# A change to a kernel

A Trainium2 kernel in raw Bass. Each change is traced through the code before it is run; then its result is given, and at the end why.

## The inputs

From the reference program:

~~~python
kernel_name = 'mk_gps_d2_gnn_r8_e6cf32'
~~~

The reference program's inputs, by name, type and shape:

~~~text
x: float32 [1250, 512]
src: int32 [41250]
dst: int32 [41250]
L0_gnn_Ws_self: float32 [3, 512, 512]
L0_gnn_Ws_neigh: float32 [3, 512, 512]
L0_gnn_bs: float32 [3, 512]
L0_mix_Wq: float32 [512, 512]
L0_mix_Wkv: float32 [1024, 512]
L0_ffn_ln_g: float32 [512]
L0_ffn_ln_b: float32 [512]
L0_ffn_Wq: float32 [512, 512]
L0_ffn_Wk: float32 [512, 512]
L0_ffn_Wv: float32 [512, 512]
L0_ffn_Wo: float32 [512, 512]
L0_ffn_qn_g: float32 [64]
L0_ffn_kn_g: float32 [64]
L0_ffn_gate_W: float32 [512, 8]
L0_ffn_gate_b: float32 [8]
L0_ffn_W1: float32 [8, 512, 256]
L0_ffn_b1: float32 [8, 256]
L0_ffn_W2: float32 [8, 256, 512]
L0_ffn_b2: float32 [8, 512]
L1_gnn_weight: float32 [512, 512]
L1_mix_W_in: float32 [512, 512]
L1_mix_b_in: float32 [512]
L1_mix_Wq: float32 [64, 32]
L1_mix_Wk: float32 [64, 32]
L1_mix_Wv: float32 [64, 64]
L1_mix_W_out: float32 [512, 512]
L1_mix_b_out: float32 [512]
L1_ffn_router_w: float32 [512, 8]
L1_ffn_w1: float32 [8, 512, 256]
L1_ffn_b1: float32 [8, 256]
L1_ffn_w2: float32 [8, 256, 512]
L1_ffn_b2: float32 [8, 512]
~~~

## The kernel

This version passes the check below. Parts that the changes do not touch are left out, as marked.

~~~python
from contextlib import ExitStack
import numpy as np
import concourse.bass as bass
from concourse import mybir
F32 = mybir.dt.float32
F32R = mybir.dt.float32r
BF16 = mybir.dt.bfloat16
I32 = mybir.dt.int32
I16 = mybir.dt.int16
ALU = mybir.AluOpType
ACT = mybir.ActivationFunctionType
AX = mybir.AxisListType
N = 1250
D = 512
P = 125
T = N // P
# ... lines 17 to 29 left out
class Chip:
    def __init__(self, nc, ctx):
        def sb(name, shape, dt):
            return ctx.enter_context(nc.sbuf_tensor(name, shape, dt))
# ... lines 34 to 38 left out
        self.ident = sb("ident", [128, 128], F32)
# ... lines 40 to 47 left out
        self.ps = ctx.enter_context(nc.psum_tensor("ps", [128, 8, 512], F32))
    def semaphore(self, name):
# ... lines 50 to 57 left out
class Edges:
    def __init__(self, nc, ctx):
        def sb(name, shape, dt):
            return ctx.enter_context(nc.sbuf_tensor(name, shape, dt))
# ... lines 62 to 75 left out
def stage_codes(c, m, x, src, dst):
# ... lines 77 to 80 left out
    wbase, low, high, meets = (m.marks[:, k, :] for k in range(4))
    marks = m.marks[:, 4:6, :].rearrange("p a w -> p (a w)")
    ends = m.few[0:2 * WINDOWS, 5:6]
    last, first, rows, before, bases, ones = (m.line[:, k, :] for k in range(6))
    loaded_x, loaded_e, const, iota, step, turned, maxed = map(c.semaphore, (
# ... lines 86 to 89 left out
    with nc.Block() as block:
        @block.sync
        def _(sp):
            sp.dma_start(m.ends[:, 0, :], src.rearrange("(s e) -> s e", s=SUPERS)).then_inc(loaded_e, 16)
            sp.dma_start(m.ends[:, 1, :], dst.rearrange("(s e) -> s e", s=SUPERS)).then_inc(loaded_e, 16)
            sp.dma_start(c.x[0:P], x.rearrange("(t p) d -> p t d", p=P)).then_inc(loaded_x, 16)
            sp.wait_ge(loaded_x, 16)
        @block.gpsimd
        def _(pool):
            nc.gpsimd.memset(c.ident[:], 0.0).then_inc(const, 1)
# ... lines 100 to 113 left out
        def _(v):
# ... lines 115 to 133 left out
            v.wait_ge(turned, 6)
# ... lines 135 to 137 left out
            v.wait_ge(turned, 7)
            nc.vector.tensor_reduce(ends, c.ps[0:2 * WINDOWS, 6, 0:SUPERS], AX.X, ALU.max).then_inc(maxed, 1)
            link(nc.vector.memset(ones, 1.0))
            v.wait_ge(turned, 8)
# ... lines 142 to 156 left out
        def _(pe):
            pe.wait_ge(const, 5)
            for k in range(6):
                pe.wait_ge(step, LOCAL if k < 3 else CODE)
                of = (local if k < 3 else code).rearrange("p (j e) -> p j e", j=SUB)
                nc.tensor.transpose(c.ps[0:P, k, 0:SUPERS], of[:, k % 3, :], c.ident[0:SUPERS, 0:SUPERS]).then_inc(turned, 1)
            pe.wait_ge(step, MARKS)
            nc.tensor.transpose(c.ps[0:2 * WINDOWS, 6, 0:SUPERS], marks, c.ident[0:SUPERS, 0:SUPERS]).then_inc(turned, 1)
            pe.wait_ge(maxed, 1)
            nc.tensor.transpose(c.ps[0:1, 7, 0:2 * WINDOWS], ends, c.ident[0:2 * WINDOWS, 0:2 * WINDOWS]).then_inc(turned, 1)
NORMAL_AT = 12
def stage_adjacency(c, m, nat):
    nc = c.nc
    minus_mean, squares, inverse, shift = (c.small[0:P, k:k + T] for k in range(0, 4 * T, T))
    hot, used, window_done, window_free, local_pool, local_act, squared, kept, moments, inverted = map(c.semaphore, (
        "hot", "used", "window_done", "window_free", "local_pool", "local_act", "squared", "kept", "moments", "inverted"))
    def bounds(engine, w):
        both = engine.value_load(m.bounds[0:1, 0, w:w + 1], min_val=0, max_val=512 * CHUNKS - 1)
        made = engine.value_load(m.bounds[0:1, 1, w:w + 1], min_val=0, max_val=(CHUNKS + PAD) * (WINDOWS + 1))
        return (engine.snap(both >> 9).with_bounds(min_val=0, max_val=CHUNKS - SUB), engine.snap(both & 511).with_bounds(min_val=SUB, max_val=CHUNKS + PAD), made)
    with nc.Block() as block:
        @block.gpsimd
        def _(pool):
            for k in range(CHUNKS + PAD):
                if k % 6:
                    nc.gpsimd.tensor_scalar(m.local_hot[:, k, :], m.iota[:, 0:P], m.lcol[:, k:k + 1], None,
                                            ALU.is_equal).then_inc(local_pool, 2 if k % 6 == 1 else 1)
        @block.vector
        def _(v):
            for w in range(WINDOWS):
                first, end, made = bounds(v, w)
                with v.Fori(first, end, STRIDE * SUB) as r:
                    for j in range(STRIDE * SUB):
                        v.wait_ge(used, made + r + (j + 1))
                        nc.vector.tensor_scalar(m.code_hot[:, j, :], m.iota[:], m.gcol[:, bass.ds(r + j, 1)],
                                                float(-W * w), ALU.subtract, ALU.is_equal).then_inc(hot, 1)
# ... lines 193 to 219 left out
        def _(act):
# ... lines 221 to 236 left out
            nc.scalar.activation(squares, squares, ACT.Sqrt, scale=1.0 / D, bias=c.eps[0:P, :]).then_inc(moments, 2)
            for w in range(WINDOWS):
# ... lines 239 to 241 left out
                nc.scalar.activation(m.counts[:, w % 3],
                                     c.ps[0:P, w % 8, 0:W].rearrange("p (d t) -> p t d", t=T),
                                     ACT.Copy).then_inc(window_free, 1)
# ... lines 245 to 250 left out
        def _(sp):
            for w in range(WINDOWS):
                sp.wait_ge(window_free, w + 1)
                if w:
                    sp.wait_ge(kept, 16 * w)
                sp.dma_start(c.adj[0:P, :, w * (W // T):(w + 1) * (W // T)].bitcast(F32), m.counts[:, w % 3]).then_inc(kept, 16)
            sp.wait_ge(kept, 16 * WINDOWS)
def load_all(block, loads, loaded):
    @block.sync
    def _(sp):
        for to, of in loads:
            sp.dma_start(to, of).then_inc(loaded, 16)
        if loads:
            sp.wait_ge(loaded, 16 * len(loads))
# ... lines 265 to 270 left out
def stage_layernorm(c, nat, to, gains=None, loads=(), twice=False, taken=False):
# ... lines 272 to 276 left out
    with ExitStack() as s:
        stats_done, moments, shifted, rooted, inverted, loaded, normal, made, copied, low_done, scaled = map(c.semaphore, (
            "stats_done", "moments", "shifted", "rooted", "inverted", "loaded", "normal", "made", "copied", "low_done", "scaled"))
        block = s.enter_context(nc.Block())
# ... lines 281 to 283 left out
        def _(act):
# ... lines 285 to 289 left out
            for g, (t0, n, k) in enumerate(tiles):
                act.wait_ge(made, g + 1)
                here, ps = to[0][:, k, t0 * P:(t0 + n) * P], c.ps[:, g % 8, 0:n * P]
                if gains is None:
                    nc.scalar.activation(here, ps, ACT.Copy).then_inc(copied, 1)
# ... lines 295 to 297 left out
        def _(pe):
            for g, (t0, n, k) in enumerate(tiles):
                pe.wait_ge(normal, t0 + n)
                if g >= 8:
                    pe.wait_ge(copied if len(to) == 1 else low_done, g - 7)
                for j in range(n):
                    ins = nc.tensor.transpose(c.ps[:, g % 8, j * P:(j + 1) * P], nat[0:P, t0 + j, 128 * k:128 * k + 128],
                                              c.ident[0:P, 0:P])
                ins.then_inc(made, 1)
        @block.vector
        def _(v):
# ... lines 309 to 330 left out
            for t in range(T):
                nc.vector.tensor_scalar(nat[0:P, t, :], of[0:P, t, :], mv[:, t, 0:1], inverse[:, t:t + 1],
                                        ALU.subtract, ALU.mult).then_inc(normal, 1)
            if len(to) == 2:
                for g, (t0, n, k) in enumerate(tiles):
                    v.wait_ge(copied, g + 1)
                    cols = slice(t0 * P, (t0 + n) * P)
                    nc.vector.tensor_tensor(to[1][:, k, cols], c.ps[:, g % 8, 0:n * P], to[0][:, k, cols].bitcast(F32),
                                            ALU.subtract).then_inc(low_done, 1)
def tiles_on_tensor(c, tiles, loads=(), only_vector=False):
    nc = c.nc
    with ExitStack() as s:
        made, scalar_out, vector_out, scalar_step, vector_step, loaded = map(c.semaphore, (
            "made", "scalar_out", "vector_out", "scalar_step", "vector_step", "loaded"))
        block = s.enter_context(nc.Block())
        @block.sync
        def _(sp):
            for to, of in loads:
                sp.dma_start(to, of).then_inc(loaded, 16)
            if loads:
                sp.wait_ge(loaded, 16 * len(loads))
# ... lines 352 to 368 left out
        def copies(engine, first, step, out):
# ... lines 370 to 374 left out
            for g in range(first, len(tiles), 1 if only_vector else 2):
                engine.wait_ge(made, g + 1)
                rows, cols, _, copy = tiles[g]
                copy(engine, c.ps[0:rows, g % 8, 0:cols], link).then_inc(out, 1)
        if not only_vector:
            @block.scalar
            def _(act):
                copies(act, 0, scalar_step, scalar_out)
        @block.vector
        def _(v):
            copies(v, 0 if only_vector else 1, vector_step, vector_out)
def is_scalar(engine):
    return engine.engine == mybir.EngineType.Activation
def copy_to(to):
    def copy(e, ps, link):
        return e.activation(to, ps, ACT.Copy) if is_scalar(e) else e.tensor_copy(to, ps)
    return copy
# ... lines 392 to 397 left out
def turned_product(w, of, rows, copy, kc=KC):
# ... lines 399 to 406 left out
def stage_degrees(c, nat, loads):
# ... lines 408 to 410 left out
    with ExitStack() as s:
        v_done, p_done, most_done, loaded, made, copied = map(c.semaphore, ("v_done", "p_done", "most_done", "loaded", "made", "copied"))
        tiles = [(t0, n, k) for t0, n in QUERIES for k in range(KC)]
        block = s.enter_context(nc.Block())
        load_all(block, loads, loaded)
        @block.scalar
        def _(act):
            for g, (t0, n, k) in enumerate(tiles):
                act.wait_ge(made, g + 1)
                nc.scalar.activation(c.xt[:, k, t0 * P:(t0 + n) * P], c.ps[:, 6 + g % 2, 0:n * P], ACT.Copy).then_inc(copied, 1)
# ... lines 421 to 496 left out
        def _(pool):
            for ap in aps:
                nc.gpsimd.memset(ap, value)
def stage_linear_quotients(c, qt, kv, tmp):
# ... lines 501 to 503 left out
    with ExitStack() as s:
        made, step, quotient, added = map(c.semaphore, ("made", "step", "quotient", "added"))
        block = s.enter_context(nc.Block())
        @block.tensor
        def _(pe):
            for t in range(T):
                if t >= 4:
                    pe.wait_ge(quotient, t - 3)
                for p in range(4):
                    ins = nc.tensor.matmul(banks[t % 4][:, p // 2, p % 2, :], qt[:, p, t * P:t * P + P], kv[:, p, :],
                                           start=True, stop=True)
                ins.then_inc(made, 1)
        @block.vector
        def _(v):
            link = chain(v, step)
            for t in range(T):
# ... lines 520 to 523 left out
                if t >= 4:
                    v.wait_ge(added, t - 3)
# ... lines 526 to 531 left out
        def _(pool):
            for t in range(T):
                pool.wait_ge(quotient, t + 1)
                x = c.x[0:P, t, :]
                nc.gpsimd.tensor_tensor(x, x, tmp[0:P, t % 4, :], ALU.add).then_inc(added, 1)
def stage_elu(c, tiles, tmp):
    nc = c.nc
    with ExitStack() as s:
        made, low, exped, out = map(c.semaphore, ("made", "low", "exped", "out"))
        block = s.enter_context(nc.Block())
        @block.tensor
        def _(pe):
            for g, (rows, cols, parts, _) in enumerate(tiles):
                if g >= 8:
                    pe.wait_ge(out, g - 7)
                for k, (l, r) in enumerate(parts):
                    ins = nc.tensor.matmul(c.ps[0:rows, g % 8, 0:cols], l, r, start=(k == 0), stop=(k == len(parts) - 1))
                ins.then_inc(made, 1)
        @block.scalar
        def _(act):
            for g, (rows, cols, _, to) in enumerate(tiles):
                act.wait_ge(low, g + 1)
                t = tmp[0:rows, g % 4, 0:cols]
                nc.scalar.activation(t, t, ACT.Exp).then_inc(exped, 1)
        @block.vector
        def _(v):
            for g in range(len(tiles) + 2):
                if g < len(tiles):
                    rows, cols, _, to = tiles[g]
# ... lines 561 to 563 left out
                    nc.vector.tensor_scalar(tmp[0:rows, g % 4, 0:cols], c.ps[0:rows, g % 8, 0:cols], 0.0, None,
                                            ALU.min).then_inc(low, 1)
                if g >= 2:
                    rows, cols, _, to = tiles[g - 2]
                    v.wait_ge(exped, g - 1)
                    nc.vector.scalar_tensor_tensor(to, c.ps[0:rows, (g - 2) % 8, 0:cols], 0.0,
                                                   tmp[0:rows, (g - 2) % 4, 0:cols], ALU.max, ALU.add).then_inc(out, 1)
def counted_sum(nc, ps, counts, parts, flip, exact, before=()):
# ... lines 572 to 575 left out
        ins = nc.tensor.matmul(ps, as_type(l), as_type(r), start=(k == 0), stop=(k == len(pairs) - 1))
# ... lines 577 to 583 left out
def stage_aggregate(c, of_t, to_t, u, b, w, loads, first):
# ... lines 585 to 587 left out
    with ExitStack() as s:
        made, mult, added, out, loaded, degrees = map(c.semaphore, ("made", "mult", "added", "out", "loaded", "degrees"))
        block = s.enter_context(nc.Block())
# ... lines 591 to 605 left out
        def _(v):
# ... lines 607 to 612 left out
            for g, (m, c0, n) in enumerate(tiles):
# ... lines 614 to 622 left out
                nc.vector.tensor_tensor(t, t, c.ps[:, 2 * (g % 4) + 1, 0:n], ALU.add).then_inc(added, 1)
        @block.scalar
        def _(act):
            if first:
                act.wait_ge(degrees, 3)
                nc.scalar.activation(c.out_n[0:P, :], c.out_n[0:P, :], ACT.Sqrt).then_inc(degrees, 1)
            for g, (m, c0, n) in enumerate(tiles):
                act.wait_ge(added, g + 1)
                nc.scalar.activation(to_t[:, m, c0:c0 + n], scratch[:, g % 2, 0:n], ACT.Relu,
                                     bias=b[:, m:m + 1]).then_inc(out, 1)
def stage_aggregate_natural(c, of_t, u, b_all, w):
    nc = c.nc
    with ExitStack() as s:
        made, step, out, taken = map(c.semaphore, ("made", "step", "out", "taken"))
        block = s.enter_context(nc.Block())
# ... lines 638 to 664 left out
def stage_split_product(c, of_t, w, u, scale=None, loads=()):
    nc = c.nc
    with ExitStack() as s:
        made, high, low, scaled, loaded = map(c.semaphore, ("made", "high", "low", "scaled", "loaded"))
        block = s.enter_context(nc.Block())
        load_all(block, loads, loaded)
        @block.tensor
        def _(pe):
            for t in range(T):
                if t >= 8:
                    pe.wait_ge(low, t - 7)
                for k in range(KC):
                    ins = nc.tensor.matmul(c.ps[0:P, t % 8, :], of_t[:, k, t * P:t * P + P], w[:, k, :], start=(k == 0),
                                           stop=(k == KC - 1))
                ins.then_inc(made, 1)
        @block.scalar
        def _(act):
            for t in range(T):
                act.wait_ge(made, t + 1)
                if scale is None:
                    nc.scalar.activation(u[0:P, 0, t, :], c.ps[0:P, t % 8, :], ACT.Copy).then_inc(high, 1)
                else:
                    value = c.scratch[0:P, t % 2, :]
                    if t >= 2:
                        act.wait_ge(low, t - 1)
                    nc.scalar.activation(value, c.ps[0:P, t % 8, :], ACT.Copy, scale=scale[:, t:t + 1]).then_inc(scaled, 1)
                    act.wait_ge(scaled, t + 1)
                    nc.scalar.activation(u[0:P, 0, t, :], value, ACT.Copy).then_inc(high, 1)
        @block.vector
        def _(v):
            for t in range(T):
                v.wait_ge(high, t + 1)
                value = c.ps[0:P, t % 8, :] if scale is None else c.scratch[0:P, t % 2, :]
                nc.vector.tensor_tensor(u[0:P, 1, t, :], value, u[0:P, 0, t, :].bitcast(F32), ALU.subtract).then_inc(low, 1)
def stage_turn_counts(c, rev, staged):
# ... lines 700 to 703 left out
    with ExitStack() as s:
        made, scalar_out, vector_out, placed0, placed1, placed2, placed3 = map(c.semaphore, (
            "made", "scalar_out", "vector_out", "placed0", "placed1", "placed2", "placed3"))
        placed = (placed0, placed1, placed2, placed3)
        block = s.enter_context(nc.Block())
        @block.tensor
        def _(pe):
            for g, (i, t0, n) in enumerate(tiles):
                if g >= 8:
                    pe.wait_ge(vector_out if g % 2 else scalar_out, (g - 8) // 2 + 1)
                for k in range(n):
                    ins = nc.tensor.transpose(c.ps[0:P, g % 8, k * P:(k + 1) * P], adj[:, t0 + k, P * i:P * i + P],
                                              c.ident[0:P, 0:P])
                ins.then_inc(made, 1)
        @block.scalar
        def _(act):
            for g in range(0, len(tiles), 2):
                n = tiles[g][2] * P
                act.wait_ge(made, g + 1)
                if g >= 4:
                    act.wait_ge(placed[g % 4], 16 * (g // 4))
                nc.scalar.activation(staged[:, g % 4, 0:n], c.ps[0:P, g % 8, 0:n], ACT.Copy).then_inc(scalar_out, 1)
        @block.vector
        def _(v):
            for g in range(1, len(tiles), 2):
                n = tiles[g][2] * P
                v.wait_ge(made, g + 1)
                if g >= 4:
                    v.wait_ge(placed[g % 4], 16 * (g // 4))
                nc.vector.tensor_copy(staged[:, g % 4, 0:n], c.ps[0:P, g % 8, 0:n]).then_inc(vector_out, 1)
        @block.sync
        def _(sp):
            for g, (i, t0, n) in enumerate(tiles):
                sp.wait_ge(vector_out if g % 2 else scalar_out, g // 2 + 1)
                sp.dma_start(rev[:, i, t0 * P:(t0 + n) * P].bitcast(F32), staged[:, g % 4, 0:n * P]).then_inc(placed[g % 4], 16)
            for k in range(4):
                sp.wait_ge(placed[k], 16 * uses[k])
def stage_graph_product(c, rev, u):
    nc = c.nc
    with ExitStack() as s:
        made, step, out = map(c.semaphore, ("made", "step", "out"))
        block = s.enter_context(nc.Block())
        @block.tensor
        def _(pe):
            def program(exact):
                for g in range(T):
                    if g >= 8:
                        pe.wait_ge(out, g - 7)
                    own = [(c.ident_r[:, 0:P], u[0:P, part, g, :]) for part in range(2)]
                    counted_sum(nc, c.ps[0:P, g % 8, :], [rev[:, t, g * P:g * P + P] for t in range(T)],
                                [[u[0:P, part, t, :] for t in range(T)] for part in range(2)], False, exact, own).then_inc(made, 1)
            by_counts(c, pe, program)
        @block.vector
        def _(v):
            for g in range(T):
                v.wait_ge(made, g + 1)
                if g >= 2:
                    v.wait_ge(out, g - 1)
                value = c.scratch[0:P, g % 2, :]
                nc.vector.tensor_scalar(value, c.ps[0:P, g % 8, :], c.out_n[0:P, g:g + 1], 0.0, ALU.mult,
                                        ALU.max).then_inc(step, 1)
                v.wait_ge(step, g + 1)
                x = c.x[0:P, g, :]
                nc.vector.tensor_tensor(x, x, value, ALU.add).then_inc(out, 1)
# ... lines 768 to 775 left out
QUERIES = [(0, 4), (4, 4), (8, 2)]
def stage_attention_constants(c, m, kg, loads):
    nc = c.nc
    with ExitStack() as s:
        zeroed, loaded = (c.semaphore(n) for n in ("zeroed", "loaded"))
        block = s.enter_context(nc.Block())
        load_all(block, loads, loaded)
        @block.gpsimd
        def _(pool):
            nc.gpsimd.memset(m.blockones, 0.0).then_inc(zeroed, 1)
            nc.gpsimd.memset(m.mask_n, 0.0).then_inc(zeroed, 1)
            nc.gpsimd.memset(m.mask_t, 0.0).then_inc(zeroed, 1)
            pool.wait_ge(zeroed, 3)
# ... lines 789 to 795 left out
        def _(v):
            nc.vector.tensor_copy(m.identb, c.ident[0:P, 0:P])
            v.wait_ge(zeroed, 3)
            nc.vector.memset(m.blockones[0:64, 0:64], 1.0)
            nc.vector.memset(m.blockones[64:128, 64:128], 1.0)
            nc.vector.tensor_copy(m.one, c.ones[0:P, 0:2])
            nc.vector.tensor_scalar(kg, kg, 8.0, None, ALU.mult)
            for par in range(2):
                nc.vector.tensor_scalar(m.ops[64:65, par, 3, :], c.ones[64:65, 0:1].to_broadcast([1, N]), -1.0, None,
                                        ALU.mult)
class Attention:
    def __init__(self, nc, ctx):
        def sb(name, shape, dt=F32):
            return ctx.enter_context(nc.sbuf_tensor("attention_" + name, shape, dt))
        self.ops = sb("ops", [128, 2, 4, N], F32R)
        self.split = sb("split", [128, 2, 2, N], F32R)
# ... lines 812 to 840 left out
def stage_attention(c, m, vh, gains, wq, wk, ot):
    nc = c.nc
    with ExitStack() as s:
        (loaded, projected, taken, squared, summed, rooted, inverted, united, high, low, placed0, placed1, scored, maxed,
         peaked, diag, rowed, levelled, turned, exped, weighed, divided, sides, high0, high1) = map(c.semaphore, (
# ... lines 846 to 849 left out
        block = s.enter_context(nc.Block())
        def rows(h):
# ... lines 852 to 861 left out
        def _(sp):
            def load(p):
                for to, of in m.loads(p, wk, wq):
                    sp.dma_start(to, of).then_inc(loaded, 16)
            def place(h):
                if h >= 2:
                    sp.wait_ge(weighed, STEPS * (h - 1))
                r, o = rows(h), m.ops[:, h % 2]
                for to, z in ((o[0:64, 1], 0), (o[0:64, 2], 1)):
                    sp.wait_ge(high, 6 * (h // 2) + 3 * (z + 1))
                    sp.dma_start(to.bitcast(F32), m.split[r, z, 0, :].bitcast(F32)).then_inc(high_placed[h % 2], 16)
                sp.wait_ge(low, 6 * (h // 2 + 1))
                for to, z, part in ((o[0:64, 0], 1, 0), (o[64:128, 0], 1, 1), (o[64:128, 1], 0, 0), (o[0:64, 3], 0, 1)):
                    sp.dma_start(to.bitcast(F32), m.split[r, z, part, :].bitcast(F32)).then_inc(placed[h % 2], 16)
            load(1)
            for h in range(HEADS):
                place(h)
                if h % 2 == 0 and 2 <= h // 2 + 1 < PAIRS:
                    sp.wait_ge(projected, 6 * (h // 2))
                    load(h // 2 + 1)
            for par in range(2):
                sp.wait_ge(placed[par], 64 * PAIRS)
                sp.wait_ge(high_placed[par], 32 * PAIRS)
        @block.tensor
        def _(pe):
# ... lines 887 to 934 left out
            def turned_scores(at):
# ... lines 936 to 951 left out
                ins.then_inc(turned, 1)
# ... lines 953 to 990 left out
        def _(act):
            def square(p, j):
# ... lines 993 to 997 left out
                if 6 * p + j >= 2:
                    act.wait_ge(low, 6 * p + j - 1)
                nc.scalar.activation(m.unit[j % 2][:, 0:n], c.ps[:, raw_bank(p, j), 0:n], ACT.Copy).then_inc(taken, 1)
# ... lines 1001 to 1005 left out
            def take_high(p, j):
# ... lines 1007 to 1012 left out
                nc.scalar.activation(m.split[:, z, 0, c0:c0 + n], m.unit[j % 2][:, 0:n], ACT.Copy).then_inc(high, 1)
            def level(h, b):
# ... lines 1015 to 1018 left out
                nc.scalar.activation(m.ops[64:65, h % 2, 2, c0:c0 + n], c.ps[0:1, 4 + (h + b) % 2, 0:n],
                                     ACT.Copy).then_inc(levelled, 1)
            def exp(at):
                q, i0, ni, j = TURNS[at % STEPS]
                w = (i0 + ni) * P - max(i0, j) * P
                act.wait_ge(turned, at + 1)
# ... lines 1025 to 1053 left out
        def _(v):
# ... lines 1055 to 1064 left out
            def take_low(p, j):
                z, c0, n = tiles[j]
                v.wait_ge(high, 6 * p + j + 1)
# ... lines 1068 to 1071 left out
                nc.vector.tensor_tensor(m.split[:, z, 1, c0:c0 + n], m.unit[j % 2][:, 0:n], m.split[:, z, 0, c0:c0 + n].bitcast(F32),
                                        ALU.subtract).then_inc(low, 1)
# ... lines 1074 to 1123 left out
def stage_gate(c, logits, coef):
# ... lines 1125 to 1127 left out
    with ExitStack() as s:
        step, exped = (c.semaphore(n) for n in ("step", "exped"))
        block = s.enter_context(nc.Block())
        @block.vector
        def _(v):
            link = chain(v, step)
            link(nc.vector.tensor_reduce(red[:, 0, :], logits, AX.X, ALU.max))
            link(nc.vector.tensor_tensor(coef, logits, red[:, 0, :].unsqueeze(2).to_broadcast(s8), ALU.subtract))
            v.wait_ge(exped, 1)
            link(nc.vector.tensor_reduce(red[:, 1, :], coef, AX.X, ALU.add))
            link(nc.vector.reciprocal(red[:, 2, :], red[:, 1, :]))
            link(nc.vector.tensor_tensor(coef, coef, red[:, 2, :].unsqueeze(2).to_broadcast(s8), ALU.mult))
        @block.scalar
        def _(act):
            act.wait_ge(step, 2)
            nc.scalar.activation(coef, coef, ACT.Exp).then_inc(exped, 1)
CAPACITY = 512
def stage_route(c, logits, coef, work):
# ... lines 1146 to 1148 left out
    expert, left, same, key, one, two, both, slots, keep, spare = (f[:, k] for k in range(10))
# ... lines 1150 to 1153 left out
    with ExitStack() as s:
        consts, step, counted, exped = map(c.semaphore, ("consts", "step", "counted", "exped"))
        block = s.enter_context(nc.Block())
        @block.gpsimd
        def _(pool):
            nc.gpsimd.iota(expert, [[0, T], [1, 8]], base=0, channel_multiplier=0,
                           allow_small_or_imprecise_dtypes=True).then_inc(consts, 1)
            nc.gpsimd.memset(upper, 1.0).then_inc(consts, 1)
            pool.wait_ge(consts, 2)
            nc.gpsimd.affine_select(out=upper, in_=upper, compare_op=ALU.is_gt, fill=0.0, base=0,
                                    pattern=[[1, P]], channel_multiplier=-1).then_inc(consts, 1)
# ... lines 1165 to 1196 left out
        def _(act):
            act.wait_ge(step, 5 + 3 + 5 + 2)
            nc.scalar.activation(e, d, ACT.Exp).then_inc(exped, 1)
        @block.tensor
        def _(pe):
            pe.wait_ge(step, 5 + 3 + 5 + 1)
            flat = both.rearrange("p t e -> p (t e)")
            nc.tensor.matmul(c.ps[0:P, 0, 0:80], upper, flat, start=True, stop=True)
            nc.tensor.matmul(c.ps[0:P, 1, 0:80], c.ones[0:P, 0:P], flat, start=True, stop=True).then_inc(counted, 1)
class Experts:
# ... lines 1207 to 1209 left out
        self.coef = self.sb("coef", [P, T, 8])[:, :, :]
        self.b1 = self.sb("b1", [128, 20])[:, :]
    def sb(self, part, shape, dt=F32):
        return self.ctx.enter_context(self.nc.sbuf_tensor(f"{self.name}_{part}", shape, dt))
    def place(self):
        self.split = self.sb("split", [128, 2, 2, 2 * KC * 256], F32R)
# ... lines 1216 to 1224 left out
        ins = nc.tensor.matmul(ps, l, r, start=(k == 0), stop=(k == len(pairs) - 1))
    return ins
def stage_experts(c, y, m, w1_d, w2_d):
# ... lines 1228 to 1232 left out
    with ExitStack() as s:
        names = ("loaded0", "loaded1", "split_high", "split_low", "hid_made", "gelued", "hid_high", "hid_low", "eo_made",
                 "eo_out", "biased")
        (loaded0, loaded1, split_high, split_low, hid_made, gelued, hid_high, hid_low, eo_made, eo_out,
         biased) = map(c.semaphore, names)
        loaded = (loaded0, loaded1)
        block = s.enter_context(nc.Block())
        @block.sync
        def _(sp):
            with sp.Fori(1, 4) as i:
                for par in range(2):
                    sp.wait_ge(split_low, i * 4 + 2 * (par - 1))
                    for to, of in m.loads(i * 2 + par, par, w1_d, w2_d):
                        sp.dma_start(to, of).then_inc(loaded[par], 16)
        @block.gpsimd
        def _(pool):
            with pool.Fori(0, 4) as i:
                for par in range(2):
                    for k, half in enumerate(halves):
                        pool.wait_ge(split_high, i * 4 + (2 * par + k + 1))
                        nc.gpsimd.tensor_tensor(m.split[:, par, 1, half], m.raw[:, par, half], m.split[:, par, 0, half].bitcast(F32),
                                                ALU.subtract).then_inc(split_low, 1)
        @block.tensor
        def _(pe):
            with pe.Fori(0, 4) as i:
                for par in range(2):
                    e = i * 2 + par
                    pe.wait_ge(split_low, i * 4 + (2 * par + 1))
                    for q, (f, c0, n) in enumerate(tiles):
# ... lines 1262 to 1273 left out
        def _(act):
# ... lines 1275 to 1278 left out
            with act.Fori(0, 4) as i:
                for par in range(2):
# ... lines 1281 to 1283 left out
                    for half in halves:
                        nc.scalar.activation(m.split[:, par, 0, half], m.raw[:, par, half], ACT.Copy).then_inc(split_high, 1)
                    bias = m.b1[:, 16 + 2 * par:18 + 2 * par]
                    nc.scalar.activation(bias, m.b1[:, bass.ds(e * 2, 2)], ACT.Copy).then_inc(biased, 1)
                    act.wait_ge(biased, e + 1)
                    for q, (f, c0, n) in enumerate(tiles):
# ... lines 1290 to 1294 left out
                        nc.scalar.activation(m.hid[:, 0, f, c0:c0 + n], m.gelu[:, q % 2, 0:n], ACT.Copy).then_inc(hid_high, 1)
        @block.vector
        def _(v):
            v.sem_inc(eo_out, 5)
            v.sem_inc(hid_low, 2)
            with v.Fori(0, 4) as i:
                for par in range(2):
                    e = i * 2 + par
                    for q, (f, c0, n) in enumerate(tiles):
                        v.wait_ge(hid_high, e * 6 + (q + 1))
                        nc.vector.tensor_tensor(m.hid[:, 1, f, c0:c0 + n], m.gelu[:, q % 2, 0:n],
                                                m.hid[:, 0, f, c0:c0 + n].bitcast(F32), ALU.subtract).then_inc(hid_low, 1)
                    for t in range(T):
                        v.wait_ge(eo_made, e * T + (2 * T + t + 1))
                        x = c.x[0:P, t, :]
                        nc.vector.scalar_tensor_tensor(x, c.ps[0:P, 3 + t % 5, :], m.coef[:, t, bass.ds(e, 1)], x,
                                                       ALU.mult, ALU.add).then_inc(eo_out, 1)
def add_to_x(c, t, extra=None):
    def copy(v, ps, link):
        x = c.x[0:P, t, :]
        if extra is not None:
            link(v.tensor_tensor(x, x, extra, ALU.add))
            link(v.tensor_tensor(x, x, ps, ALU.add))
            return take_moments(c, v, t, link)
        return v.tensor_tensor(x, x, ps, ALU.add)
    return copy
def split_tiles_on_tensor(c, tiles, loads=()):
    nc = c.nc
    with ExitStack() as s:
        made, high_done, low_done, loaded = map(c.semaphore, ("made", "high_done", "low_done", "loaded"))
        block = s.enter_context(nc.Block())
        load_all(block, loads, loaded)
        @block.tensor
        def _(pe):
            for g, (rows, cols, make, _, _) in enumerate(tiles):
                if g >= 8:
                    pe.wait_ge(low_done, g - 7)
                make(c.ps[0:rows, g % 8, 0:cols]).then_inc(made, 1)
        @block.scalar
        def _(act):
            for g, (rows, cols, _, high, _) in enumerate(tiles):
                act.wait_ge(made, g + 1)
                nc.scalar.activation(high, c.ps[0:rows, g % 8, 0:cols], ACT.Copy).then_inc(high_done, 1)
        @block.vector
        def _(v):
            for g, (rows, cols, _, high, low) in enumerate(tiles):
                v.wait_ge(high_done, g + 1)
                nc.vector.tensor_tensor(low, c.ps[0:rows, g % 8, 0:cols], high.bitcast(F32), ALU.subtract).then_inc(low_done, 1)
def product_split(c, w, of, y):
    def make(m, c0, n):
        def on(ps):
            for k in range(KC):
                ins = c.nc.tensor.matmul(ps, w[:, k, 128 * m:128 * m + 128], of[:, k, c0:c0 + n], start=(k == 0), stop=(k == KC - 1))
            return ins
        return on
    return [(128, n, make(m, c0, n)) + tuple(part[:, m, c0:c0 + n] for part in y) for m in range(KC) for c0, n in COLS]
def mixture(c, name, make_y, gate_w, gate_b, b1, w1, b2, w2, route, after=()):
    nc = c.nc
    with ExitStack() as ctx:
        m = Experts(nc, ctx, name)
        split_y = m.sb("y", [128, 2, KC, N], F32R)
        y = [split_y[:, part] for part in range(2)]
# ... lines 1357 to 1363 stand in the diff
            c.recycle()
            small = [(gw[:], gate_w.rearrange("(k p) e -> p k e", p=128)), (m.b1[:, 0:16], b1.rearrange("e (f p) -> p (e f)", p=128)),
                     (b2_sb, b2)]
            if gate_b is not None:
                small.append((gb, gate_b.rearrange("(e o) -> e o", o=1)))
            with ExitStack() as within:
                make_y(within, y, small + m.loads(0, 0, w1, w2) + m.loads(1, 1, w1, w2))
            stage_split(c, gw[:], gw_split)
            tiles_on_tensor(c, [(8, n, [(gw_split[:, i, k, :], y[j][:, k, c0:c0 + n]) for k in range(KC) for i, j in ((0, 0), (0, 1), (1, 0))],
                                 copy_to(lt[:, c0:c0 + n]) if gate_b is None else biased_to(lt[:, c0:c0 + n], gb)) for c0, n in COLS], after)
            tiles_on_tensor(c, [(P, 80, ("turn", [lt[:, t * P:t * P + P] for t in range(T)]),
                                 copy_to(logits.rearrange("p t e -> p (t e)")))])
            if route:
# ... lines 1377 to 1387 stand in the diff
        high = c.semaphore("high")
        block = s.enter_context(nc.Block())
        @block.vector
        def _(v):
            nc.vector.tensor_copy(to[:, 0], of).then_inc(high, 1)
            v.wait_ge(high, 1)
            nc.vector.tensor_tensor(to[:, 1], of, to[:, 0].bitcast(F32), ALU.subtract)
def stage_queries_and_values(c, xm, wqv, qn, vn, ke):
    nc = c.nc
    r = c.small[:, 0:8]
    tiles = [(t, m) for t in range(T) for m in range(KC)]
    with ExitStack() as s:
        made, scalar_out, vector_out, step, exped = map(c.semaphore, ("made", "scalar_out", "vector_out", "step", "exped"))
        block = s.enter_context(nc.Block())
        @block.tensor
        def _(pe):
            for g, (t, m) in enumerate(tiles):
                if g >= 8:
                    pe.wait_ge(vector_out if g % 2 else scalar_out, (g - 8) // 2 + 1)
                nc.tensor.matmul(c.ps[0:P, g % 8, 0:192], xm[:, m, t * P:t * P + P], wqv, start=True, stop=True).then_inc(made, 1)
        @block.scalar
        def _(act):
            for g, (t, m) in enumerate(tiles):
                if g % 2:
                    continue
                if g == 8:
                    act.wait_ge(step, 2)
                    for j in range(2):
                        nc.scalar.activation(ke[:, j, :], ke[:, j, :], ACT.Exp, bias=r[:, 2 + j:3 + j],
                                             accum_out=r[:, 4 + j:5 + j]).then_inc(exped, 1)
                act.wait_ge(made, g + 1)
                nc.scalar.activation(qn[:, t, 64 * m:64 * m + 64], c.ps[0:P, g % 8, 0:64], ACT.Copy)
                nc.scalar.activation(vn[0:P, t, 128 * m:128 * m + 128], c.ps[0:P, g % 8, 64:192], ACT.Copy).then_inc(scalar_out, 1)
        @block.vector
        def _(v):
# ... lines 1423 to 1425 left out
            for g, (t, m) in enumerate(tiles):
# ... lines 1427 to 1436 left out
def stage_keys_and_queries(c, q, ke, kn, vn, kvb):
# ... lines 1438 to 1441 left out
    with ExitStack() as s:
        step, exped, turned, copied, made = map(c.semaphore, ("step", "exped", "turned", "copied", "made"))
        block = s.enter_context(nc.Block())
        @block.tensor
        def _(pe):
            for t in range(T):
                if t >= 6:
                    pe.wait_ge(copied, t - 5)
                for j in range(2):
                    ins = nc.tensor.transpose(c.ps[0:P, t % 6, 128 * j:128 * j + 128], ke[:, j, t * P:t * P + P], c.ident[:, :])
                ins.then_inc(turned, 1)
# ... lines 1453 to 1460 left out
        def _(act):
            for t in range(T):
                act.wait_ge(turned, t + 1)
                nc.scalar.activation(kn[:, t, :], c.ps[0:P, t % 6, 0:256], ACT.Copy).then_inc(copied, 1)
            act.wait_ge(step, 2)
            nc.scalar.activation(q, q, ACT.Exp).then_inc(exped, 1)
            for j in range(2):
                act.wait_ge(made, j + 1)
                for h in range(4):
                    nc.scalar.activation(kvb[32 * h:32 * h + 32, j, 64 * h:64 * h + 64],
                                         c.ps[32 * h:32 * h + 32, 6 + j, 64 * h:64 * h + 64], ACT.Copy)
        @block.vector
        def _(v):
            link = chain(v, step)
            link(nc.vector.tensor_reduce(r[:, 0, :], g, AX.X, ALU.max))
            link(nc.vector.tensor_tensor(g, g, wide(r[:, 0, :]), ALU.subtract))
            v.wait_ge(exped, 1)
            link(nc.vector.tensor_reduce(r[:, 1, :], g, AX.X, ALU.add))
            link(nc.vector.reciprocal(r[:, 2, :], r[:, 1, :]))
            link(nc.vector.tensor_tensor(g, g, wide(r[:, 2, :]), ALU.mult))
def stage_l1_mix(c, a, wk, wqv, b_in, qn, kn):
# ... lines 1482 to 1490 left out
    tiles_on_tensor(c, turned_product(c.w[:, 1], c.xt, D, lambda m, cols: biased_to(xm[:, m, cols], b_in[:, m:m + 1])),
                    [weight(c, 0, a["L1_mix_W_out"]), (b_out, a["L1_mix_b_out"].partition_broadcast(P))])
    tiles_on_tensor(c, [(128, n, [(wk[:, k, :], xm[:, 2 * g + k, c0:c0 + n]) for k in range(2)],
# ... lines 1494 to 1497 left out
    tiles_on_tensor(c, [(128, n * P, ("turn", [qn[:, t, 128 * g:128 * g + 128] for t in range(t0, t0 + n)]),
                         copy_to(qt[:, g, t0 * P:(t0 + n) * P])) for g in range(2) for t0, n in QUERIES])
# ... lines 1500 to 1504 left out
        ctx.enter_context(nc.allow_non_contiguous_dma(reason="bias and gain vectors of 512 values, by feature"))
# ... lines 1506 to 1516 left out
def layer0_graph(c, a):
    nc = c.nc
    with ExitStack() as ctx:
        def sb(within, name, shape, dt=F32):
            return within.enter_context(nc.sbuf_tensor("graph_" + name, shape, dt))
# ... lines 1522 to 1533 left out
        with ExitStack() as second:
            ha = c.nat[:].rearrange("p t d -> p (t d)")[:, 0:KC * N].rearrange("p (k n) -> p k n", k=KC)
            hb = sb(second, "hb", [128, KC, N])
            u = sb(second, "u", [128, 2, T, D], F32R)
            c.scratch = sb(second, "scratch", [128, 2, 418])
            b_all = sb(second, "b_all", [P, D])[:, :]
# ... lines 1540 to 1552 left out
def layer0_attention(c, a):
    nc = c.nc
    with ExitStack() as ctx:
        c.recycle()
        c.xt = ctx.enter_context(nc.sbuf_tensor("ffn_xt", [128, KC, N], F32))
        kept = nc.dram_tensor("kept_x", (N, D), F32, kind="Internal").ap().rearrange("(t p) d -> p t d", p=P)
        qg, kg = c.gain[:, 8:9], c.gain[:, 9:10]
        ot = c.x[:].rearrange("p t d -> p (t d)")[:, 0:KC * N].rearrange("p (k n) -> p k n", k=KC)
        with ExitStack() as inner:
            vh = inner.enter_context(nc.sbuf_tensor("ffn_v", [128, T, PAIRS * 192], F32))
            split_v = vh[:].rearrange("p t (a b d) -> p t a b d", a=PAIRS, b=3)
            with ExitStack() as first:
                c.nat = first.enter_context(nc.sbuf_tensor("ffn_nat", [128, T, D], F32))
                c.w = first.enter_context(nc.sbuf_tensor("ffn_w", [128, 1, KC, D], F32))
# ... lines 1567 to 1573 left out
                def to_v(t):
                    def copy(e, ps, link):
                        to, of = split_v[0:P, t, :, 0:3:2, :], ps.rearrange("p (a b d) -> p a b d", a=PAIRS, b=2)
                        return e.activation(to, of, ACT.Copy) if is_scalar(e) else e.tensor_copy(to, of)
                    return copy
                tiles_on_tensor(c, natural_product(c.xt, c.w[:, 0], to_v), [(kept, c.x[0:P])])
            with ExitStack() as second:
# ... lines 1581 to 1588 left out
    def outputs(stack, y, loads):
        w = stack.enter_context(nc.sbuf_tensor("ffn_wo", [128, KC, D], F32))
        tiles_on_tensor(c, [], [(w[:], a["L0_ffn_Wo"].rearrange("(k p) n -> p k n", p=128))])
# ... lines 1592 to 1594 left out
def layer1(c, a):
    nc = c.nc
    with ExitStack() as ctx:
        def sb(within, name, shape, dt=F32):
            return within.enter_context(nc.sbuf_tensor("layer1_" + name, shape, dt))
        c.recycle()
        c.xt = sb(ctx, "xt", [128, KC, N])
        c.w = sb(ctx, "w", [128, 2, KC, D])
        wk, wqv, b_in = sb(ctx, "wk", [128, 2, 128])[:, :, :], sb(ctx, "wqv", [128, 192])[:, :], sb(ctx, "b_in", [128, 4])[:, :]
        heads = [(b_in, column(a["L1_mix_b_in"]))]
        for h in range(2):
            rows = slice(64 * h, 64 * h + 64)
            for k in range(2):
                heads.append((wk[rows, k, 64 * k + 32 * h:64 * k + 32 * h + 32], a["L1_mix_Wk"]))
            heads.append((wqv[rows, 32 * h:32 * h + 32], a["L1_mix_Wq"]))
            heads.append((wqv[rows, 64 + 64 * h:128 + 64 * h], a["L1_mix_Wv"]))
        memsets(c, [wk, wqv])
        with ExitStack() as first:
            c.nat = sb(first, "norm", [128, T, D])
            stage_layernorm(c, c.nat, [c.xt], None, [weight(c, 0, a["L1_gnn_weight"])])
        with ExitStack() as second:
            rev = sb(second, "rev", [P, T, N], F32R)
            u = sb(second, "u", [128, 2, T, D], F32R)
            c.scratch = sb(second, "scratch", [128, 4, 512])
            stage_turn_counts(c, rev, c.scratch[0:P])
            c.recycle()
            stage_split_product(c, c.xt, c.w[:, 0], u, c.out_n[0:P, :], [weight(c, 1, a["L1_mix_W_in"])] + heads)
            stage_graph_product(c, rev, u)
        c.big, c.nat = sb(ctx, "big", [128, 14000]), sb(ctx, "nat", [128, T, D])
        with ExitStack() as third:
            stage_l1_mix(c, a, wk, wqv, b_in, sb(third, "qn", [P, T, 256])[:, :, :], sb(third, "kn", [P, T, 256])[:, :, :])
    def normalised(stack, y, loads):
        nat = stack.enter_context(nc.sbuf_tensor("mix1_nat", [128, T, D], F32))
        stage_layernorm(c, nat, y, None, loads, False, True)
    mixture(c, "mix1", normalised, a["L1_ffn_router_w"], None, a["L1_ffn_b1"],
            a["L1_ffn_w1"], a["L1_ffn_b2"], a["L1_ffn_w2"], True)
def finish(c, out):
    nc = c.nc
    with ExitStack() as s:
        stored = c.semaphore("stored")
# ... lines 1635 to 1642 stand in the diff
    nc = bacc.Bacc("TRN2", target_bir_lowering=False, num_devices=1)
    arrays, aps = {}, {}
    for name, value in inputs.items():
        a = np.ascontiguousarray(value)
        arrays["in_" + name] = a
        aps[name] = nc.dram_tensor("in_" + name, a.shape, mybir.dt.from_np(a.dtype), kind="ExternalInput").ap()
    out = nc.dram_tensor("out", (N, D), F32, kind="ExternalOutput").ap()
    build(nc, aps, out)
    return run_bass_kernel_spmd(nc, [arrays], core_ids=[0]).results[0]["out"]
~~~

## The check

Each version is built for the chip and then run in the instruction-level simulator with its race detector on. The run must end, and the outputs must be finite and agree with the reference within bounds. A version can fail by a data race, a semaphore race, a deadlock, NaN or inf, wrong values, a read of memory that it has not written, or a refusal by the build. The simulator fills memory that was never written with NaN and refuses most reads of bytes that still belong to an earlier tile.

## Change 1, to the kernel above

~~~diff
--- before.py
+++ after.py
@@ -1357,7 +1357,8 @@
         with ExitStack() as gate:
             def sb(part, shape, dt=F32):
                 return gate.enter_context(nc.sbuf_tensor(f"{name}_{part}", shape, dt))
-            lt, coef_t, logits = sb("lt", [8, N])[:, :], sb("coef_t", [8, N])[:, :], sb("logits", [P, T, 8])[:, :, :]
+            lt, logits = sb("lt", [8, N])[:, :], sb("logits", [P, T, 8])[:, :, :]
+            weights_k, biases_k = sb("weights_k", [72, N], F32R), sb("biases_k", [72, D], F32R)
             gw, gb, b2_sb = sb("gw", [128, KC, 8]), sb("gb", [8, 1])[:, :], sb("b2", [8, D])[:, :]
             gw_split = sb("gw_split", [128, 2, KC, 8], F32R)
             work = sb("work", [128, 1900])
@@ -1377,11 +1378,58 @@
                 stage_route(c, logits, m.coef, work)
             else:
                 stage_gate(c, logits, m.coef)
-            tiles_on_tensor(c, [(8, n * P, ("turn", [m.coef[:, t, :] for t in range(t0, t0 + n)]),
-                                 copy_to(coef_t[:, t0 * P:(t0 + n) * P])) for t0, n in QUERIES])
-            tiles_on_tensor(c, [(P, D, [(coef_t[:, t * P:t * P + P], b2_sb)], add_to_x(c, t)) for t in range(T)], only_vector=True)
+            stage_weighted_biases(c, m.coef, b2_sb, weights_k, biases_k)
         m.place()
         stage_experts(c, y, m, w1, w2)
+def stage_weighted_biases(c, coef, b2, weights_k, biases_k):
+    nc = c.nc
+    high, low, again = slice(0, 8), slice(64, 72), slice(32, 40)
+    with ExitStack() as s:
+        zeroed, turned, split, high_done, low_done, made, added = map(c.semaphore, (
+            "zeroed", "turned", "split", "high_done", "low_done", "made", "added"))
+        block = s.enter_context(nc.Block())
+        @block.gpsimd
+        def _(pool):
+            nc.gpsimd.memset(biases_k[:].bitcast(F32), 0.0).then_inc(zeroed, 1)
+            nc.gpsimd.memset(weights_k[:].bitcast(F32), 0.0).then_inc(zeroed, 1)
+        @block.tensor
+        def _(pe):
+            for q, (t0, n) in enumerate(QUERIES):
+                for k in range(n):
+                    ins = nc.tensor.transpose(c.ps[0:8, q, k * P:(k + 1) * P], coef[:, t0 + k, :], c.ident[0:P, 0:P])
+                ins.then_inc(turned, 1)
+            pe.wait_ge(split, 3)
+            for t in range(T):
+                pe.wait_ge(low_done, min(t // 4 + 1, 3))
+                pe.wait_ge(high_done, 2 * min(t // 4 + 1, 3))
+                if t >= 5:
+                    pe.wait_ge(added, t - 4)
+                nc.tensor.matmul(c.ps[0:P, 3 + t % 5, :], weights_k[:, t * P:t * P + P], biases_k[:, :], start=True,
+                                 stop=True).then_inc(made, 1)
+        @block.scalar
+        def _(act):
+            act.wait_ge(zeroed, 2)
+            for q, (t0, n) in enumerate(QUERIES):
+                act.wait_ge(turned, q + 1)
+                cols = slice(t0 * P, (t0 + n) * P)
+                nc.scalar.activation(weights_k[high, cols], c.ps[0:8, q, 0:n * P], ACT.Copy).then_inc(high_done, 1)
+                nc.scalar.activation(weights_k[again, cols], c.ps[0:8, q, 0:n * P], ACT.Copy).then_inc(high_done, 1)
+        @block.vector
+        def _(v):
+            v.wait_ge(zeroed, 2)
+            nc.vector.tensor_copy(biases_k[high, :], b2).then_inc(split, 1)
+            nc.vector.tensor_copy(biases_k[low, :], b2).then_inc(split, 1)
+            v.wait_ge(split, 1)
+            nc.vector.tensor_tensor(biases_k[again, :], b2, biases_k[high, :].bitcast(F32), ALU.subtract).then_inc(split, 1)
+            for q, (t0, n) in enumerate(QUERIES):
+                v.wait_ge(high_done, 2 * q + 1)
+                cols = slice(t0 * P, (t0 + n) * P)
+                nc.vector.tensor_tensor(weights_k[low, cols], c.ps[0:8, q, 0:n * P], weights_k[high, cols].bitcast(F32),
+                                        ALU.subtract).then_inc(low_done, 1)
+            for t in range(T):
+                v.wait_ge(made, t + 1)
+                x = c.x[0:P, t, :]
+                nc.vector.tensor_tensor(x, x, c.ps[0:P, 3 + t % 5, :], ALU.add).then_inc(added, 1)
 def stage_split(c, of, to):
     nc = c.nc
     with ExitStack() as s:
@@ -1635,8 +1683,10 @@
         block = s.enter_context(nc.Block())
         @block.sync
         def _(sp):
-            sp.dma_start(out.rearrange("(t p) d -> p t d", p=P), c.x[0:P]).then_inc(stored, 16)
-            sp.wait_ge(stored, 16)
+            rows = out.rearrange("(t p) d -> p t d", p=P)
+            sp.dma_start(rows[0:112], c.x[0:112]).then_inc(stored, 16)
+            sp.dma_start(rows[112:P], c.x[112:P]).then_inc(stored, 16)
+            sp.wait_ge(stored, 32)
 def kernel(**inputs):
     import concourse.bacc as bacc
     from concourse.bass_utils import run_bass_kernel_spmd
~~~

### Trace

1. The hunks, in order.
   - Gate allocations: `coef_t` [8, N] goes; `weights_k` [72, N] and `biases_k` [72, D], both F32R, arrive.
   - The bias block: two `tiles_on_tensor` calls become `stage_weighted_biases`, with banks 0 to 2 for transposes, banks 3 to 7 for products, and seven semaphores.
   - `finish`: one store becomes two, on partitions 0:112 and 112:125, with `stored` awaited at 32.

2. Allocation. `coef_t` took 1250*4 = 5000 bytes per partition. The new pair takes 5000 + 2048, so growth is 2048 bytes. Several allocations are left out, so a full total cannot be formed. `m.place()` still comes after the gate stack closes. No printed line still uses `coef_t`.

3. Algebra of the 72-row product. Are the three parts paired properly? Rows 0:8 hold the rounded weights and rounded biases. Rows 32:40 hold the rounded weights and `b2 - biases_k[high]`. Rows 64:72 hold the weight residue and the rounded biases. The sum is wh*bh + wh*bl + wl*bh, leaving only residue times residue. Rows 8:32 and 40:64 must be zero on both sides, and the two Pool memsets cover all 72 rows. The numbers are sound.

4. Memset order. `zeroed` reaches 2 after both memsets, and both Activation and Vector begin with `wait_ge(zeroed, 2)`. Tensor does not wait on it directly, but reads only after `split` 3, `high_done` and `low_done`, all incremented by engines past that wait. Zeros cannot land over real rows, and no unwritten row is read.

5. Operand legality. Writes start at partitions 0, 32 and 64. The Activation copy from PSUM partitions 0:8 to 32:40 has the same form as the passing copy from `c.ps[0:1, ...]` to `m.ops[64:65, ...]`, which already moves start quadrants. The Vector subtraction into 32:40 has two SBUF inputs, `b2` and `biases_k[high]`, both starting in quadrant 0. The subtraction into 64:72 has one PSUM input and one SBUF input at partition 0, so at most one tensor input comes from PSUM. Products take K=72, 125 stationary columns and 512 moving columns, which fills one 2 KiB bank. Pool touches only SBUF. These operands are legal.

6. `split`. Vector issues two copies, each adding 1, then waits for 1 before the subtraction that reads the high rows. Could the second copy meet that wait first? The Trainium skill's PSUM page states that the VectorE queue is strict FIFO, and both increments belong to that one queue. The first copy is the one that writes the rows read. Tensor waits for 3, the total. That count closes.

7. Tensor trips. The transposes cover tiles 0..3 in bank 0, 4..7 in bank 1 and 8,9 in bank 2, with 500, 500 and 250 columns. At t=0 the waits are `low_done` 1 and `high_done` 2; at t=4, 2 and 4; at t=8 and 9, 3 and 6. Those equal the completed groups. At t=5 bank 3 is reused with `added` 1, meaning t=0 was consumed. At t=9 bank 7 is reused with `added` 5, meaning t=4 was consumed. Vector finishes all three `split` writes and all three subtractions before it waits on `made`, and each `added` count that Tensor waits for needs only earlier products, so there is no cycle.

8. Transposes against readers. Activation reads bank q after `turned` q+1, which is on the group's last transpose. Vector reads bank q only after an Activation increment that itself followed `turned`. Tensor goes on to bank q+1 and later to 3..7, never back to 0..2 in this stage. Tensor writes meet no reader.

9. Activation beside Vector on banks 0..2. The writes are:
   `activation(weights_k[high, cols], c.ps[0:8, q, ...])` then `activation(weights_k[again, cols], c.ps[0:8, q, ...])`, each adding 1 to `high_done`.
   Vector does `v.wait_ge(high_done, 2 * q + 1)` and then reads `c.ps[0:8, q, 0:n * P]`.
   - q=0: the first activation makes `high_done` 1, and Vector is released. The second activation, next on its queue, reads bank 0, partitions 0:8, 500 columns. Vector reads the same bank and partitions. What orders these two? `high_done` 2 would, but Vector does not wait for it.
   - q=1: the threshold is 3, reached by the first activation of group 1; the second again reads bank 1 beside Vector.
   - q=2: the threshold is 5, and bank 2 has 250 columns read by both.
   The data dependency on `weights_k[high]` is met, and the SBUF destinations (32:40 against 64:72) are disjoint. The shared access is the PSUM bank. The PSUM page says that two different engines on one bank and quadrant at once collide, reads against reads included, with wrong data for the readers.

10. Could Activation always be done by then? The second activation has no semaphore wait between it and the first, so it starts right behind the release of Vector. With 500 elements it lasts several hundred nanoseconds. In q=0 Vector's preceding work is three copies of 512 columns on `b2`, which may delay it while Activation passes ahead, since both start from `zeroed`. Yet that is timing and no line enforces it; for q=1 and q=2 Vector may already be waiting. By contrast, `stage_split_product` and `split_tiles_on_tensor` let Vector read only after Activation's sole read of the bank. The pair here is unordered.

11. Block edges. `b2_sb` arrives through `small`, given to `make_y`, ahead of this stage. `m.coef` comes from `stage_gate` or `stage_route` in an earlier block. The replaced block's `add_to_x(c, t)` had no `extra`, so a plain add to `c.x` replaces it exactly.

12. `finish`. The two stores cover disjoint rows 0:112 and 112:125 of the same rearranged output. Both add 16 to `stored`, and the only wait is for 32, the full sum, so shared use of the semaphore is harmless. Nothing is left unwritten.

13. Weighing. Values, counts, zero rows and operands hold. The one fault found is step 9: Activation's second read and Vector's read of the same PSUM bank and quadrant, released by `2 * q + 1` where the second read is the increment to `2 * q + 2`. It recurs for every group and in each mixture. The forecast is a PSUM bank conflict in the first call of `stage_weighted_biases`. The remaining doubt is whether the check reports two reads.

Verdict before the run: it fails with a data race (chance of passing: 27 in 100).

### Result

The version failed with a data race.

~~~text
PsumBankConflict: PSUM bank conflict (core 0): DVE READ(ps) and the earlier Activation READ(ps) both use PSUM bank 0, partitions 0-31, and nothing orders them: the earlier instruction is Activation instruction #609 and engine DVE is only synchronized with Activation instructions through #608.
Prior Instruction I-14656 : ACT Activation out=[dt.float32r@mix0_weights_k_set+40000:[[1250, 8], [1, 500]]] in=[dt.float32@ps_set:[[4096, 8], [1, 500]], 0, 1, 0] func=ActivationFunctionType.Copy  update:S[high_done_169]++1
Current Instruction I-14671 : DVE TensorTensor wait:S[high_done_169]>=1 out=[dt.float32r@mix0_weights_k_set+80000:[[1250, 8], [1, 500]]] in=[dt.float32@ps_set:[[4096, 8], [1, 500]], dt.float32@mix0_weights_k_set:[[1250, 8], [1, 500]]] op=AluOpType.subtract  update:S[low_done_170]++1
~~~

## Trying a fix

Step 9 found it: DVE, released at `high_done` 1, reads bank 0, partitions 0-31, while Activation #609, the copy to rows 32:40 (`mix0_weights_k_set+40000`), is unordered; only #608 is awaited. Vector's wait must count both copies: `2 * q + 2`.

~~~diff
--- before.py
+++ after.py
@@ -1423,5 +1423,5 @@
             nc.vector.tensor_tensor(biases_k[again, :], b2, biases_k[high, :].bitcast(F32), ALU.subtract).then_inc(split, 1)
             for q, (t0, n) in enumerate(QUERIES):
-                v.wait_ge(high_done, 2 * q + 1)
+                v.wait_ge(high_done, 2 * q + 2)
                 cols = slice(t0 * P, (t0 + n) * P)
                 nc.vector.tensor_tensor(weights_k[low, cols], c.ps[0:8, q, 0:n * P], weights_k[high, cols].bitcast(F32),
~~~

Activation adds two to `high_done` per group, so thresholds 2, 4 and 6 cover both reads of banks 0, 1 and 2, and 6 is the total. Activation waits only on `zeroed` and `turned`, so no cycle arises. Tensor's waits already use the same counts. The products, the adds to `c.x` and the split store in `finish` come after the stop and may hide another fault, but their counts close. Chance of passing: 88 in 100.

The patched version passed the check.

The pass confirms that waiting for both copies orders the reads of banks 0 to 2. It cures the fault and gives up only the overlap of a group's `again` copy with its subtraction; the patched version was not run on a chip. "Vector's wait must count both copies" is too strong: after a wait for the `high` copy, the `again` copy could read `weights_k[high, cols]` in SBUF instead.

## Why change 1 failed

The deciding rule is in the Trainium skill's PSUM page: two engines on one bank and quadrant at once collide, reads against reads included. That page measured wrong data for colliding readers and status 1004 on trn2, so a chip would be exposed whenever the reads overlap. Before the change, `tiles_on_tensor` gave each tile's bank to one reader, Activation or Vector. This kernel on a chip: not run.

The trace in hindsight. The forecast was right, by the real cause, and step 9 decided it.

Step 10 is false where it says "three copies of 512 columns": Vector's preceding work is two `tensor_copy` and one `tensor_tensor` subtraction. Step 3 is too strong where it says that rows 8:32 and 40:64 "must be zero on both sides": zeros on one side and finite values on the other leave the same sum.

The result settles the doubt in step 13: the check does report two reads. The patched version keeps the rest of change 1, so the row placement, the `split` counts, the bank reuse and the split store in `finish` pass the simulator together. Steps 2 and 11 rested partly on left-out lines.

To carry over. When two engines access one PSUM bank in the same quadrant, reads included, check that a wait orders each such pair of accesses, in either direction. A wait for the instruction that produced an SBUF operand does not cover a later access to the bank by the same engine.
